# A change to a kernel

A Trainium2 kernel in raw Bass. Each change is traced through the code before it is run; then its result is given, and at the end why.

## The inputs

From the reference program:

~~~python
kernel_name = 'mk_xattn_ffn_d1_seqx_r8_81d914'
~~~

The reference program's inputs, by name, type and shape:

~~~text
x: float32 [8, 56, 128]
ctx_1024: float32 [8, 1500, 128]
mask_BxS_ik0: int32 [8, 56]
L0_xattn_Wq: float32 [128, 1024]
L0_xattn_Wkv: float32 [128, 2048]
L0_xattn_Wout: float32 [1024, 128]
L0_xattn_bout: float32 [128]
L0_ffn_w1: float32 [8, 128, 512]
L0_ffn_b1: float32 [8, 512]
L0_ffn_w2: float32 [8, 512, 128]
L0_ffn_b2: float32 [8, 128]
~~~

## The kernel

This version passes the check below.

~~~python
from contextlib import ExitStack
import concourse.bass as bass
from concourse import mybir
F32 = mybir.dt.float32
F32R = mybir.dt.float32r
I32 = mybir.dt.int32
ALU = mybir.AluOpType
ACT = mybir.ActivationFunctionType
AX = mybir.AxisListType
HEADS = 16
DIM_HEAD = 64
SCALE = DIM_HEAD ** -0.5
MASK_NEG = 1000000.0
LN_EPS = 1e-5
GELU_CUBIC = 0.044715
GELU_SLOPE = 2.0 * (2.0 / 3.141592653589793) ** 0.5
P = 128
class Batch:
    def __init__(self, i, off):
        self.i, self.off, self.parity = i, off, off % 2
    def at(self, c, k):
        if self.i is None:
            return c * self.off + k
        return self.i * (2 * c) + (c * self.off + k)
    def later(self, n):
        return Batch(self.i, self.off + n)
class Tally:
    def __init__(self, per_round, rounds):
        self.per_round, self.rounds, self.n, self.i, self.start = per_round, rounds, 0, None, 0
    def enter(self, i):
        self.i, self.start = i, self.n
    def leave(self):
        assert self.n - self.start == self.per_round, (self.n - self.start, self.per_round)
        self.i, self.n = None, self.start + self.per_round * self.rounds
    def value(self, n=None):
        n = self.n if n is None else n
        return n if self.i is None else self.i * self.per_round + n
    def add(self):
        self.n += 1
        return self.value()
def wait(eng, sem, value):
    if not isinstance(value, int) or value > 0:
        eng.wait_ge(sem, value)
def xattn_ffn(nc, x, ctx, ctx_t, mask_q, wq_t, wk_t, wv_t, w_out, b_out, w1, b1_t, w2, b2, out):
    B, N, D = x.shape
    M = ctx.shape[1]
    E, _, FF = w1.shape
    TM = 12
    MT = M // TM
    Q = HEADS * N
    QT = Q // P
    CH = Q // 2
    KM = 3
    MC = M // KM
    PAIRS = B // 2
    ROUNDS = PAIRS - 1
    FT = FF // P
    HP = HEADS // 2
    TOK = 64
    RING = 3
    assert D == P and MT * TM == M and QT * P == Q and MC * KM == M and E == B and TM % RING == 0
    MAX_AT = [(1, 1), (1, 2), (2, 0), (2, 1), (2, 2), (4, 1), (4, 2), (5, 0), (5, 1), (5, 2), (6, 0), (6, 2),
              (7, 0), (7, 1), (7, 2), (8, 1), (9, 0), (9, 1), (9, 2), (10, 0), (10, 1)]
    SUM_AT, Y_AT, ZT_AT, HID_AT, OUT_AT = (3, 0), (6, 1), (8, 0), (8, 2), (11, 2)
    SUM_DRAINED = (4, 0)
    FOLD_AT = [(3, 0), (3, 1), (3, 2), (4, 0)]
    assert len(MAX_AT) == QT * KM
    FIRST_JOBS = 4 + 1 + 2 * QT * KM + 4
    ROUND_JOBS = 2 * (QT * KM + 2) + 4
    with ExitStack() as stack:
        def sb(name, shape, dt=F32):
            return stack.enter_context(nc.sbuf_tensor(name, shape, dt))
        def sem(name):
            return stack.enter_context(nc.semaphore(name))
        ctx_raw = sb("ctx_raw", [P, TM, D])
        ctxt_raw = sb("ctxt_raw", [P, M])
        ctx_hi = sb("ctx_hi", [P, 2, TM, D], F32R)
        ctx_lo = sb("ctx_lo", [P, 2, TM, D], F32R)
        ctxt_hi = sb("ctxt_hi", [P, 2, M], F32R)
        ctxt_lo = sb("ctxt_lo", [P, 2, M], F32R)
        qk = sb("qk", [P, B, Q])
        qk_hi = sb("qk_hi", [P, 2, Q], F32R)
        qk_lo = sb("qk_lo", [P, 2, Q], F32R)
        ex = sb("ex", [P, RING, Q])
        ex_hi = sb("ex_hi", [P, RING, Q], F32R)
        ex_lo = sb("ex_lo", [P, RING, Q], F32R)
        ex_sum = sb("ex_sum", [P, 2, Q])
        shift_diag = sb("shift_diag", [P, 2, QT, P], F32R)
        chunk_max = sb("chunk_max", [P, KM, QT])
        row_max = sb("row_max", [P, 3, QT])
        att = sb("att", [P, Q])
        log_sum = sb("log_sum", [P, Q])
        inv_sum = sb("inv_sum", [P, Q])
        att_n = sb("att_n", [P, HEADS, P])
        wqk_raw = ex[:, :, :].rearrange("p r q -> p (r q)")[:, 0:2 * HP * P].rearrange("p (w j d) -> p w j d", w=2, j=HP)
        wvo_raw = att_n[:, :, :].rearrange("p (w j) d -> p w j d", w=2)
        w_qk = sb("w_qk", [P, HEADS, P])
        w_vo = sb("w_vo", [P, HEADS, P])
        w1_sb = sb("w1_sb", [P, 2, FF])
        w2_sb = sb("w2_sb", [P, 2, FT, P])
        b1_sb = sb("b1_sb", [P, E * FT])
        b2_sb = sb("b2_sb", [P, PAIRS, D])
        bout_sb = sb("bout_sb", [P, D])
        x_tok = sb("x_tok", [P, PAIRS, D])
        xn_tok = log_sum[:, 0:PAIRS * D].rearrange("p (i d) -> p i d", d=D)
        xn_t = inv_sum[:, 0:PAIRS * P].rearrange("p (i n) -> p i n", n=P)
        stats = sb("stats", [P, PAIRS, 6])
        meanvar = sb("meanvar", [P, PAIRS, 2])
        veps = sb("veps", [P, PAIRS])
        logv = sb("logv", [P, PAIRS])
        rstd0 = sb("rstd0", [P, PAIRS])
        corr = sb("corr", [P, PAIRS])
        rstd = sb("rstd", [P, PAIRS])
        mask_sb = sb("mask_sb", [P, B * QT], I32)
        negpen = sb("negpen", [P, B * QT])
        x1 = sb("x1", [P, D])
        x2 = sb("x2", [P, D])
        z = sb("z", [P, D])
        z_t = sb("z_t", [P, P])
        hid = sb("hid", [P, 2 * FT, TOK])
        hid_u = sb("hid_u", [P, 2 * FT, TOK])
        hid_e = sb("hid_e", [P, 2 * FT, TOK])
        out_sb = sb("out_sb", [P, D])
        ident = sb("ident", [P, P])
        ident8 = sb("ident8", [P, P])
        ones = sb("ones", [P, P])
        ones_r = sb("ones_r", [P, P], F32R)
        ps_s = stack.enter_context(nc.psum_tensor("ps_s", [P, 2, 2, 512], F32))
        ps_a = stack.enter_context(nc.psum_tensor("ps_a", [P, 2, 512], F32))
        ps_x = stack.enter_context(nc.psum_tensor("ps_x", [P, 2, 512], F32))
        x_in, wqk_in, wvo_in, small_in = sem("x_in"), sem("wqk_in"), sem("wvo_in"), sem("small_in")
        ctxt_in, ctx_in, ffn_in, out_stored = sem("ctxt_in"), sem("ctx_in"), sem("ffn_in"), sem("out_stored")
        x_zeroed, const_step, ident_ready, xb_ready = sem("x_zeroed"), sem("const_step"), sem("ident_ready"), sem("xb_ready")
        xn_ready, att_n_zeroed, qk_filled, qk_drained = sem("xn_ready"), sem("att_n_zeroed"), sem("qk_filled"), sem("qk_drained")
        ctxt_hi_ready, ctxt_lo_ready = sem("ctxt_hi_ready"), sem("ctxt_lo_ready")
        ctx_hi_ready, ctx_lo_ready = sem("ctx_hi_ready"), sem("ctx_lo_ready")
        qk_hi_ready, qk_lo_ready = sem("qk_hi_ready"), sem("qk_lo_ready")
        shift_ready = sem("shift_ready")
        scores_ready, ex_ready, ex_hi_ready, ex_lo_ready = sem("scores_ready"), sem("ex_ready"), sem("ex_hi_ready"), sem("ex_lo_ready")
        ex_summed, pv_done, att_ready = sem("ex_summed"), sem("pv_done"), sem("att_ready")
        job_ready, job_free = sem("job_ready"), sem("job_free")
        inv_ready, att_n_ready = sem("inv_ready"), sem("att_n_ready")
        var_ready, rstd_ready, z_ready = sem("var_ready"), sem("rstd_ready"), sem("z_ready")
        gelu_in_ready, gelu_exp_ready, gelu_ready = sem("gelu_in_ready"), sem("gelu_exp_ready"), sem("gelu_ready")
        gelu_capped, sigmoid_ready = sem("gelu_capped"), sem("sigmoid_ready")
        vec_step, act_step = sem("vec_step"), sem("act_step")
        block = stack.enter_context(nc.Block())
        def half(t):
            return t.rearrange("p (c q) -> p c q", c=2)
        def new_jobs():
            return Tally(ROUND_JOBS, ROUNDS)
        @block.sync
        def _(sp):
            sp.dma_start(wqk_raw[:, 0], wq_t).then_inc(wqk_in, 16)
            sp.dma_start(wqk_raw[:, 1], wk_t).then_inc(wqk_in, 16)
            def load_batch(b):
                n = b.at(1, 0)
                wait(sp, ctxt_lo_ready, b.at(KM, 0))
                sp.dma_start(ctxt_raw[:, :], ctx_t[bass.ds(n, 1), :, :].rearrange("a d m -> d (a m)")).then_inc(ctxt_in, 16)
                wait(sp, ctx_lo_ready, b.at(KM, 0))
                sp.dma_start(ctx_raw[0:MT, :, :], ctx[bass.ds(n, 1), :, :].rearrange("a (t p) d -> p (a t) d", t=TM)).then_inc(ctx_in, 16)
            def load_experts(i):
                sp.dma_start(w1_sb[:, :, :], w1[bass.ds(i * 2, 2), :, :].rearrange("e d f -> d e f")).then_inc(ffn_in, 16)
                for e in range(2):
                    sp.dma_start(w2_sb[:, e, :, :], w2[bass.ds(i * 2 + e, 1), :, :].rearrange("a (t p) d -> p (a t) d", p=P)).then_inc(ffn_in, 16)
            def store_pair(i, drained):
                sp.wait_ge(job_free, drained)
                for e in range(2):
                    sp.dma_start(out[bass.ds(i * 2 + e, 1), :, :].rearrange("a n d -> (a n) d"),
                                 out_sb[TOK * e:TOK * e + N, :]).then_inc(out_stored, 16)
            load_batch(Batch(None, 0))
            sp.dma_start(mask_sb[:, :], mask_q).then_inc(small_in, 16)
            sp.dma_start(b1_sb[:, :], b1_t).then_inc(small_in, 16)
            sp.dma_start(b2_sb[:, :, :], b2).then_inc(small_in, 16)
            sp.dma_start(bout_sb[:, :], b_out).then_inc(small_in, 16)
            sp.dma_start(wvo_raw[:, 0], wv_t).then_inc(wvo_in, 16)
            sp.dma_start(wvo_raw[:, 1], w_out).then_inc(wvo_in, 16)
            load_experts(0)
            load_batch(Batch(None, 1))
            load_batch(Batch(None, 2))
            with sp.Fori(0, ROUNDS - 1) as i:
                load_batch(Batch(i, 3))
                load_batch(Batch(i, 4))
                store_pair(i, i * ROUND_JOBS + FIRST_JOBS + ROUND_JOBS)
                load_experts(i + 1)
            load_batch(Batch(None, B - 1))
            store_pair(ROUNDS - 1, FIRST_JOBS + ROUNDS * ROUND_JOBS)
            load_experts(ROUNDS)
            store_pair(ROUNDS, FIRST_JOBS + ROUNDS * ROUND_JOBS + 2 + 2 + 4)
            sp.wait_ge(out_stored, 32 * PAIRS)
        @block.tensor
        def _(pe):
            jobs = new_jobs()
            def job():
                wait(pe, job_free, jobs.value(jobs.n - 1))
                bank = jobs.n % 2
                jobs.add()
                return ps_x[:, bank, :]
            def fold_job(raw, n):
                j0, r = 4 * (n // 2), n % 2
                bank = job()
                if n == 0:
                    pe.wait_ge(wqk_in if raw is wqk_raw else wvo_in, 32)
                for j in range(j0, j0 + 4):
                    mm = nc.tensor.matmul(bank[:, (j - j0) * P:(j - j0 + 1) * P],
                                          raw[64 * r:64 * r + 64, 0, j, :], raw[64 * r:64 * r + 64, 1, j, :],
                                          start=True, stop=True)
                mm.then_inc(job_ready, 1)
            def scores(b, t, between):
                u = b.parity
                wait(pe, ex_hi_ready, b.at(TM, t - 1))
                if t == 0:
                    if b.i is None and b.off == 0:
                        pe.wait_ge(qk_drained, HEADS)
                    pe.wait_ge(ctxt_lo_ready, b.at(KM, KM))
                    pe.wait_ge(qk_lo_ready, b.at(2, 2))
                rows = slice(t * MT, (t + 1) * MT)
                chunks = [slice(c * CH, (c + 1) * CH) for c in range(2)]
                dst = [ps_s[0:MT, t % 2, c, 0:CH] for c in range(2)]
                for n, (a, q) in enumerate([(ctxt_hi, qk_hi), (ctxt_hi, qk_lo), (ctxt_lo, qk_hi)]):
                    if n == 2:
                        between()
                    for c in range(2):
                        nc.tensor.matmul(dst[c], a[:, u, rows], q[:, u, chunks[c]], start=(n == 0), stop=False)
                if t == 0:
                    pe.wait_ge(shift_ready, b.at(1, 1))
                diag = shift_diag[:, u, :, :].rearrange("p t q -> p (t q)")
                for c in range(2):
                    mm = nc.tensor.matmul(dst[c], ones_r[:, 0:MT], diag[:, chunks[c]], start=False, stop=True)
                mm.then_inc(scores_ready, 1)
            def probs_ctx(b, t, between=None):
                u = b.parity
                pe.wait_ge(ex_lo_ready, b.at(TM, t + 1))
                if t == 0:
                    pe.wait_ge(ctx_lo_ready, b.at(KM, KM))
                    wait(pe, att_ready, b.at(1, 0))
                terms = [(ctx_hi, ex_hi), (ctx_hi, ex_lo), (ctx_lo, ex_hi)]
                for n, (a, e) in enumerate(terms):
                    if n == 2 and between is not None:
                        between()
                    for c in range(2):
                        mm = nc.tensor.matmul(ps_a[:, c, 0:CH], a[0:MT, u, t, :], e[0:MT, t % RING, c * CH:(c + 1) * CH],
                                              start=(t == 0 and n == 0), stop=(t == TM - 1 and n == 2))
                mm.then_inc(pv_done, 1)
            def max_job(b, k, t):
                bank = job()
                u = b.parity
                nc.tensor.matmul(bank[:, 0:MC], qk_hi[:, u, t * P:(t + 1) * P], ctxt_hi[:, u, k * MC:(k + 1) * MC],
                                 start=True, stop=True).then_inc(job_ready, 1)
            def sum_jobs(b):
                pe.wait_ge(ex_summed, b.at(TM - 1, TM - 1))
                for c in range(2):
                    nc.tensor.matmul(job()[:, 0:CH], ones[0:MT, :], ex_sum[0:MT, b.parity, c * CH:(c + 1) * CH],
                                     start=True, stop=True).then_inc(job_ready, 1)
            def y_job(pair):
                bank = job()
                pe.wait_ge(att_n_ready, pair.at(1, 4))
                for h in range(HEADS):
                    mm = nc.tensor.matmul(bank[:, 0:D], att_n[:, h, :], w_vo[:, h, :], start=(h == 0), stop=(h == HEADS - 1))
                mm.then_inc(job_ready, 1)
            zt_drained = [None]
            def zt_job(pair):
                bank = job()
                pe.wait_ge(z_ready, pair.at_pair(1))
                nc.tensor.transpose(bank[:, 0:P], z[:, :], ident[:, :]).then_inc(job_ready, 1)
                zt_drained[0] = jobs.value()
            def hidden_job(pair):
                bank = job()
                pe.wait_ge(job_free, zt_drained[0])
                pe.wait_ge(ffn_in, pair.at_pair(1, 48))
                for e in range(2):
                    for f in range(FT):
                        g = e * FT + f
                        mm = nc.tensor.matmul(bank[:, g * TOK:(g + 1) * TOK], w1_sb[:, e, f * P:(f + 1) * P],
                                              z_t[:, e * TOK:(e + 1) * TOK], start=True, stop=True)
                mm.then_inc(job_ready, 1)
            def out_job(pair):
                bank = job()
                pe.wait_ge(gelu_ready, pair.at_pair(1))
                for e in range(2):
                    for f in range(FT):
                        mm = nc.tensor.matmul(bank[e * TOK:(e + 1) * TOK, 0:D], hid[:, e * FT + f, :], w2_sb[:, e, f, :],
                                              start=(f == 0), stop=(f == FT - 1))
                mm.then_inc(job_ready, 1)
            def iteration(b, prepare=True, pair=None):
                def jobs_at(at):
                    if b.off == 0 and at in FOLD_AT:
                        fold_job(wvo_raw, FOLD_AT.index(at))
                    if b.off > 0 and at == SUM_AT:
                        sum_jobs(b.later(-1))
                    if prepare and at in MAX_AT:
                        k, t = divmod(MAX_AT.index(at), QT)
                        if t == 0:
                            pe.wait_ge(ctxt_hi_ready, b.later(1).at(KM, k + 1))
                        if (k, t) == (0, 0):
                            pe.wait_ge(qk_hi_ready, b.later(1).at(1, 0))
                        max_job(b.later(1), k, t)
                    if pair is not None:
                        for place, do in ((Y_AT, y_job), (ZT_AT, zt_job), (HID_AT, hidden_job), (OUT_AT, out_job)):
                            if at == place:
                                do(pair)
                for t in range(TM):
                    scores(b, t, lambda: jobs_at((t, 0)))
                    jobs_at((t, 1))
                    if t >= 2:
                        probs_ctx(b, t - 2, lambda: jobs_at((t, 2)))
                    elif b.off > 0:
                        probs_ctx(b.later(-1), TM - 2 + t, lambda: jobs_at((t, 2)))
                    else:
                        jobs_at((t, 2))
            for n in range(4):
                fold_job(wqk_raw, n)
            bank = job()
            pe.wait_ge(xn_ready, 1)
            pe.wait_ge(ident_ready, 1)
            for i in range(PAIRS):
                mm = nc.tensor.transpose(bank[:, i * P:(i + 1) * P], xn_tok[:, i, :], ident[:, :])
            mm.then_inc(job_ready, 1)
            pe.wait_ge(job_free, jobs.value())
            maxima = 0
            for h in range(HEADS + 1):
                if h < HEADS:
                    wait(pe, qk_drained, h - 3)
                    nc.tensor.matmul(ps_s[:, h // 2 % 2, h % 2, 0:B * N].rearrange("p (b n) -> p b n", b=B), w_qk[:, h, :],
                                     xn_t[:, :, :].rearrange("p i (e n) -> p (i e) n", e=2)[:, :, 0:N],
                                     start=True, stop=True).then_inc(qk_filled, 1)
                for _ in range(2 if h < HEADS else QT * KM):
                    t, k = divmod(maxima, KM)
                    if t < QT and (t + 1) * P <= h * N:
                        pe.wait_ge(qk_drained, -(-(t + 1) * P // N))
                        if maxima == 0:
                            pe.wait_ge(ctxt_hi_ready, KM)
                        max_job(Batch(None, 0), k, t)
                        maxima += 1
            iteration(Batch(None, 0))
            with pe.Fori(0, ROUNDS) as i:
                jobs.enter(i)
                iteration(Batch(i, 1))
                iteration(Batch(i, 2), pair=Pair(i))
            jobs.leave()
            last = Batch(None, B - 1)
            iteration(last, prepare=False)
            for t in range(TM - 2, TM):
                probs_ctx(last, t)
            sum_jobs(last)
            pair = Pair(None, ROUNDS)
            y_job(pair)
            zt_job(pair)
            hidden_job(pair)
            out_job(pair)
        @block.scalar
        def _(act):
            jobs = new_jobs()
            steps = Tally(2 * 2 + 1 + 1, ROUNDS)
            def exponentials(b, t):
                slot = t % RING
                src = ps_s[0:MT, t % 2, :, 0:CH]
                act.wait_ge(scores_ready, b.at(TM, t + 1))
                wait(act, ex_lo_ready, b.at(TM, t - RING + 1))
                wait(act, ex_summed, b.at(TM - 1, max(t - RING, 1)) if t >= RING else b.at(TM - 1, t - RING + 1))
                nc.scalar.activation(half(ex[0:MT, slot, :]), src, ACT.Exp, scale=SCALE).then_inc(ex_ready, 1)
                wait(act, pv_done, b.at(TM, t - RING + 1))
                nc.scalar.activation(half(ex_hi[0:MT, slot, :]), src, ACT.Exp, scale=SCALE).then_inc(ex_hi_ready, 1)
            def ctxt_hi_chunk(b, k):
                act.wait_ge(ctxt_in, b.at(16, 16))
                nc.scalar.copy(ctxt_hi[:, b.parity, k * MC:(k + 1) * MC], ctxt_raw[:, k * MC:(k + 1) * MC]).then_inc(ctxt_hi_ready, 1)
            def ctx_hi_chunk(b, k):
                act.wait_ge(ctx_in, b.at(16, 16))
                tiles = slice(k * TM // KM, (k + 1) * TM // KM)
                nc.scalar.copy(ctx_hi[0:MT, b.parity, tiles, :], ctx_raw[0:MT, tiles, :]).then_inc(ctx_hi_ready, 1)
            def qk_hi_part(b):
                src = qk[:, b.off, :] if b.i is None else qk[:, bass.ds(b.at(1, 0), 1), :].rearrange("p a q -> p (a q)")
                nc.scalar.copy(qk_hi[:, b.parity, :], src).then_inc(qk_hi_ready, 1)
            def att_out(b):
                act.wait_ge(pv_done, b.at(TM, TM))
                wait(act, att_n_ready, b.at(2, 0))
                nc.scalar.copy(half(att[:, :]), ps_a[:, :, 0:CH]).then_inc(att_ready, 1)
            def inverse_sums(b):
                for c in range(2):
                    n = jobs.n
                    jobs.add()
                    cols = slice(c * CH, (c + 1) * CH)
                    act.wait_ge(job_ready, jobs.value(n + 1))
                    if c == 0:
                        wait(act, att_n_ready, b.at(2, 0))
                    nc.scalar.activation(log_sum[:, cols], ps_x[:, n % 2, 0:CH], ACT.Ln).then_inc(act_step, 1)
                    act.wait_ge(act_step, steps.add())
                    nc.scalar.activation(inv_sum[:, cols], log_sum[:, cols], ACT.Exp, scale=-1.0).then_inc(inv_ready, 1)
            def inverse_std(n, value):
                act.wait_ge(var_ready, value)
                nc.scalar.activation(logv[:, 0:n], veps[:, 0:n], ACT.Ln).then_inc(act_step, 1)
                act.wait_ge(act_step, steps.add())
                nc.scalar.activation(rstd0[:, 0:n], logv[:, 0:n], ACT.Exp, scale=-0.5).then_inc(rstd_ready, 1)
            def gelu_exp(pair):
                act.wait_ge(gelu_in_ready, pair.at_pair(1))
                nc.scalar.activation(hid_e[:, :, :], hid_u[:, :, :], ACT.Exp, scale=-GELU_SLOPE).then_inc(gelu_exp_ready, 1)
            def gelu_sigmoid(pair):
                act.wait_ge(gelu_capped, pair.at_pair(1))
                nc.scalar.activation(hid_e[:, :, :], hid_u[:, :, :], ACT.Ln, bias=1.0).then_inc(act_step, 1)
                act.wait_ge(act_step, steps.add())
                nc.scalar.activation(hid_u[:, :, :], hid_e[:, :, :], ACT.Exp, scale=-1.0).then_inc(sigmoid_ready, 1)
            def iteration(b, prepare=True, pair=None):
                for t in range(TM):
                    if t == SUM_AT[0] and b.off > 0:
                        jobs.n += sum(at < SUM_AT for at in MAX_AT) if prepare else 0
                        inverse_sums(b.later(-1))
                        jobs.n += sum(at > SUM_AT for at in MAX_AT) if prepare else 0
                        jobs.n += 4 if pair is not None else 0
                    if pair is not None:
                        if t == Y_AT[0] + 1:
                            inverse_std(1, pair.at_pair(2))
                        if t == HID_AT[0] + 2:
                            gelu_exp(pair)
                        if t == HID_AT[0] + 3:
                            gelu_sigmoid(pair)
                    exponentials(b, t)
                    if prepare and t == 0:
                        qk_hi_part(b.later(1))
                    if t == 1 and b.off > 0:
                        att_out(b.later(-1))
                    if prepare and t < KM:
                        ctxt_hi_chunk(b.later(1), t)
                    if prepare and 6 <= t < 6 + KM:
                        ctx_hi_chunk(b.later(1), t - 6)
            pair_x = x.rearrange("(i e) n d -> e n i d", e=2)
            act.wait_ge(x_zeroed, 1)
            for e in range(2):
                act.dma_start(x_tok[TOK * e:TOK * e + N, :, :], pair_x[e]).then_inc(x_in, 16)
            nc.scalar.preload_act_table_set("natural_log_exp_and_others")
            inverse_std(PAIRS, 1)
            for k in range(KM):
                ctxt_hi_chunk(Batch(None, 0), k)
            for h in range(HEADS):
                act.wait_ge(qk_filled, h + 1)
                src = ps_s[:, h // 2 % 2, h % 2, 0:B * N]
                nc.scalar.copy(qk[:, :, h * N:(h + 1) * N], src.rearrange("p (b n) -> p b n", b=B))
                last = nc.scalar.copy(qk_hi[:, 0, h * N:(h + 1) * N], src[:, 0:N])
                last.then_inc(qk_drained, 1)
            for k in range(KM):
                ctx_hi_chunk(Batch(None, 0), k)
            jobs.n = FIRST_JOBS
            iteration(Batch(None, 0))
            with act.Fori(0, ROUNDS) as i:
                jobs.enter(i)
                steps.enter(i)
                iteration(Batch(i, 1))
                iteration(Batch(i, 2), pair=Pair(i))
            jobs.leave()
            steps.leave()
            last = Batch(None, B - 1)
            iteration(last, prepare=False)
            att_out(last)
            inverse_sums(last)
            pair = Pair(None, ROUNDS)
            inverse_std(1, pair.at_pair(2))
            gelu_exp(pair)
            gelu_sigmoid(pair)
        @block.vector
        def _(dve):
            jobs = new_jobs()
            steps = Tally(2 * (3 + 2) + 2 + 4 + 1, ROUNDS)
            def step(ins):
                ins.then_inc(vec_step, 1)
                dve.wait_ge(vec_step, steps.add())
            def filled():
                n = jobs.n
                dve.wait_ge(job_ready, jobs.value(n + 1))
                jobs.add()
                return ps_x[:, n % 2, :]
            def lo_part(b, t):
                slot = t % RING
                dve.wait_ge(ex_hi_ready, b.at(TM, t + 1))
                wait(dve, pv_done, b.at(TM, t - RING + 1))
                nc.vector.tensor_tensor(ex_lo[0:MT, slot, :], ex[0:MT, slot, :], ex_hi[0:MT, slot, :].bitcast(F32),
                                        ALU.subtract).then_inc(ex_lo_ready, 1)
            def max_part(k, t):
                nc.vector.tensor_reduce(chunk_max[:, k, t:t + 1], filled()[:, 0:MC], AX.X, ALU.max).then_inc(job_free, 1)
            def shifts(b):
                dve.wait_ge(job_free, jobs.value())
                step(nc.vector.tensor_reduce(row_max[:, 0, :], chunk_max[:, :, :].rearrange("p k t -> p t k"), AX.X, ALU.max))
                pen = negpen[:, b.off * QT:(b.off + 1) * QT] if b.i is None else negpen[:, bass.ds(b.at(QT, 0), QT)]
                step(nc.vector.scalar_tensor_tensor(out=row_max[:, 1, :], in0=row_max[:, 0, :], scalar=SCALE, in1=pen,
                                                    op0=ALU.mult, op1=ALU.add))
                step(nc.vector.scalar_tensor_tensor(out=row_max[:, 2, :], in0=row_max[:, 1, :], scalar=-1.0, in1=pen,
                                                    op0=ALU.mult, op1=ALU.add))
                nc.vector.tensor_tensor(shift_diag[:, b.parity, :, :],
                                        ident8[:, :].unsqueeze(1).to_broadcast([P, QT, P]),
                                        row_max[:, 2, :].unsqueeze(2).to_broadcast([P, QT, P]), ALU.mult).then_inc(shift_ready, 1)
            def normalise_att(b):
                for c in range(2):
                    bank = filled()
                    cols = slice(c * CH, (c + 1) * CH)
                    dve.wait_ge(inv_ready, b.at(2, c + 1))
                    nc.vector.tensor_tensor(log_sum[:, cols], bank[:, 0:CH], inv_sum[:, cols], ALU.mult).then_inc(job_free, 1)
                    dve.wait_ge(job_free, jobs.value())
                    step(nc.vector.scalar_tensor_tensor(out=inv_sum[:, cols], in0=log_sum[:, cols], scalar=2.0, in1=inv_sum[:, cols],
                                                        op0=ALU.subtract, op1=ALU.mult, reverse0=True))
                    if c == 0:
                        dve.wait_ge(att_ready, b.at(1, 1))
                    heads = slice(c * HP, (c + 1) * HP)
                    nc.vector.tensor_tensor(att_n[:, heads, TOK * b.parity:TOK * b.parity + N],
                                            att[:, cols].rearrange("p (h n) -> p h n", n=N),
                                            inv_sum[:, cols].rearrange("p (h n) -> p h n", n=N), ALU.mult).then_inc(att_n_ready, 1)
            def refine_rstd(n, value):
                dve.wait_ge(rstd_ready, value)
                step(nc.vector.tensor_tensor(corr[:, 0:n], veps[:, 0:n], rstd0[:, 0:n], ALU.mult))
                step(nc.vector.tensor_tensor(rstd[:, 0:n], corr[:, 0:n], rstd0[:, 0:n], ALU.mult))
                step(nc.vector.tensor_scalar(corr[:, 0:n], rstd[:, 0:n], -0.5, 1.5, ALU.mult, ALU.add))
                step(nc.vector.tensor_tensor(rstd[:, 0:n], corr[:, 0:n], rstd0[:, 0:n], ALU.mult))
            def residual(pair):
                bank = filled()
                nc.vector.tensor_tensor(x1[:, :], bank[:, 0:D], pair.pick(x_tok), ALU.add).then_inc(job_free, 1)
                dve.wait_ge(job_free, jobs.value())
                step(nc.vector.bn_stats(stats[:, 0, :], x1[:, :]))
                nc.vector.tensor_tensor(x2[:, :], x1[:, :], pair.pick(b2_sb), ALU.add)
                step(nc.vector.bn_aggr(meanvar[:, 0, :], stats[:, 0, :]))
                nc.vector.tensor_scalar(veps[:, 0:1], meanvar[:, 0, 1:2], LN_EPS, None, ALU.add).then_inc(var_ready, 1)
            def normalise(pair):
                refine_rstd(1, pair.at_pair(2))
                nc.vector.tensor_scalar(z[:, :], x1[:, :], meanvar[:, 0, 0:1], rstd[:, 0:1], ALU.subtract, ALU.mult).then_inc(z_ready, 1)
            def z_transposed():
                nc.vector.tensor_copy(z_t[:, :], filled()[:, 0:P]).then_inc(job_free, 1)
            def hidden(pair):
                bank = filled()
                n = 2 * FT
                b1 = b1_sb[:, pair.off * n:(pair.off + 1) * n] if pair.i is None else b1_sb[:, bass.ds(pair.i * n, n)]
                nc.vector.tensor_tensor(hid[:, :, :], bank.rearrange("p (g n) -> p g n", n=TOK),
                                        b1.unsqueeze(2).to_broadcast([P, n, TOK]), ALU.add).then_inc(job_free, 1)
                dve.wait_ge(job_free, jobs.value())
                step(nc.vector.scalar_tensor_tensor(out=hid_e[:, :, :], in0=hid[:, :, :], scalar=GELU_CUBIC, in1=hid[:, :, :],
                                                    op0=ALU.mult, op1=ALU.mult))
                nc.vector.scalar_tensor_tensor(out=hid_u[:, :, :], in0=hid_e[:, :, :], scalar=1.0, in1=hid[:, :, :],
                                               op0=ALU.add, op1=ALU.mult).then_inc(gelu_in_ready, 1)
            def gelu_cap(pair):
                dve.wait_ge(gelu_exp_ready, pair.at_pair(1))
                nc.vector.tensor_scalar(hid_u[:, :, :], hid_e[:, :, :], 2.0 ** 63, None, ALU.min).then_inc(gelu_capped, 1)
            def gelu(pair):
                dve.wait_ge(sigmoid_ready, pair.at_pair(1))
                nc.vector.tensor_tensor(hid[:, :, :], hid[:, :, :], hid_u[:, :, :], ALU.mult).then_inc(gelu_ready, 1)
            def output(pair):
                wait(dve, out_stored, pair.at_pair(0, 32))
                nc.vector.tensor_tensor(out_sb[:, :], filled()[:, 0:D], x2[:, :], ALU.add).then_inc(job_free, 1)
            def folded(dst, n):
                w = dst[:, :, :].rearrange("p (j r) d -> p r j d", r=2)[:, n % 2, 4 * (n // 2):4 * (n // 2) + 4, :]
                nc.vector.tensor_copy(w, filled().rearrange("p (j d) -> p j d", d=P)).then_inc(job_free, 1)
            def iteration(b, prepare=True, pair=None):
                def drain(at):
                    if b.off == 0 and at in FOLD_AT:
                        folded(w_vo, FOLD_AT.index(at))
                    if b.off > 0 and at == SUM_DRAINED:
                        normalise_att(b.later(-1))
                    if prepare and at in MAX_AT:
                        max_part(*divmod(MAX_AT.index(at), QT))
                    if pair is not None:
                        if at == Y_AT:
                            residual(pair)
                        if at == ZT_AT:
                            z_transposed()
                        if at == HID_AT:
                            hidden(pair)
                        if at == OUT_AT:
                            output(pair)
                for t in range(TM):
                    drain((t, 0))
                    if t > 0:
                        lo_part(b, t - 1)
                    elif b.off > 0:
                        lo_part(b.later(-1), TM - 1)
                    if pair is not None:
                        if t == ZT_AT[0] - 1:
                            normalise(pair)
                        if t == HID_AT[0] + 2:
                            gelu_cap(pair)
                        if t == HID_AT[0] + 3:
                            gelu(pair)
                    if prepare and t == TM - 1:
                        shifts(b.later(1))
                    drain((t, 1))
                    drain((t, 2))
            nc.vector.memset(x_tok[:, :, :], 0.0).then_inc(x_zeroed, 1)
            step(nc.vector.memset(ones[:, :], 1.0))
            step(nc.vector.tensor_copy(ones_r[:, :], ones[:, :]))
            dve.wait_ge(x_in, 32)
            for i in range(PAIRS):
                nc.vector.bn_stats(stats[:, i, :], x_tok[:, i, :]).then_inc(vec_step, 1)
                steps.add()
            dve.wait_ge(vec_step, steps.value())
            for i in range(PAIRS):
                nc.vector.bn_aggr(meanvar[:, i, :], stats[:, i, :]).then_inc(vec_step, 1)
                steps.add()
            dve.wait_ge(vec_step, steps.value())
            nc.vector.tensor_scalar(veps[:, 0:PAIRS], meanvar[:, :, 1], LN_EPS, None, ALU.add).then_inc(var_ready, 1)
            refine_rstd(PAIRS, 1)
            for i in range(PAIRS):
                nc.vector.tensor_scalar(xn_tok[:, i, :], x_tok[:, i, :], meanvar[:, i, 0:1], rstd[:, i:i + 1],
                                        ALU.subtract, ALU.mult).then_inc(vec_step, 1)
                steps.add()
            dve.wait_ge(vec_step, steps.value())
            dve.wait_ge(ident_ready, 1)
            nc.vector.tensor_scalar(ident8[:, :], ident[:, :], 1.0 / SCALE, None, ALU.mult).then_inc(xn_ready, 1)
            for n in range(4):
                folded(w_qk, n)
            nc.vector.tensor_copy(xn_t[:, :, :].rearrange("p i q -> p (i q)"), filled()).then_inc(job_free, 1)
            dve.wait_ge(small_in, 64)
            step(nc.vector.tensor_scalar(negpen[:, :], mask_sb[:, :], MASK_NEG, -MASK_NEG, ALU.mult, ALU.add))
            for i in range(PAIRS):
                ins = nc.vector.tensor_tensor(x_tok[:, i, :], x_tok[:, i, :], bout_sb[:, :], ALU.add)
                ins.then_inc(vec_step, 1)
                steps.add()
            dve.wait_ge(vec_step, steps.value())
            for t in range(QT):
                for k in range(KM):
                    max_part(k, t)
            shifts(Batch(None, 0))
            iteration(Batch(None, 0))
            dve.wait_ge(att_n_zeroed, 1)
            with dve.Fori(0, ROUNDS) as i:
                jobs.enter(i)
                steps.enter(i)
                iteration(Batch(i, 1))
                iteration(Batch(i, 2), pair=Pair(i))
            jobs.leave()
            steps.leave()
            last = Batch(None, B - 1)
            iteration(last, prepare=False)
            lo_part(last, TM - 1)
            normalise_att(last)
            pair = Pair(None, ROUNDS)
            residual(pair)
            normalise(pair)
            z_transposed()
            hidden(pair)
            gelu_cap(pair)
            gelu(pair)
            output(pair)
        @block.gpsimd
        def _(pool):
            def add_tile(b, t):
                pool.wait_ge(ex_ready, b.at(TM, t + 1))
                dst = ex_sum[0:MT, b.parity, :]
                left = ex[0:MT, 0, :] if t == 1 else dst
                if t > 1:
                    pool.wait_ge(ex_summed, b.at(TM - 1, t - 1))
                nc.gpsimd.tensor_tensor(dst, left, ex[0:MT, t % RING, :], ALU.add).then_inc(ex_summed, 1)
            def qk_lo_chunk(b, c):
                if b.i is None and b.off == 0:
                    pool.wait_ge(qk_drained, HP * (c + 1))
                else:
                    pool.wait_ge(qk_hi_ready, b.at(1, 0))
                cols = slice(c * CH, (c + 1) * CH)
                src = qk[:, b.off, cols] if b.i is None else qk[:, bass.ds(b.at(1, 0), 1), cols].rearrange("p a q -> p (a q)")
                nc.gpsimd.tensor_tensor(qk_lo[:, b.parity, cols], src, qk_hi[:, b.parity, cols].bitcast(F32),
                                        ALU.subtract).then_inc(qk_lo_ready, 1)
            def ctxt_lo_chunk(b, k):
                pool.wait_ge(ctxt_hi_ready, b.at(KM, k + 1))
                cols = slice(k * MC, (k + 1) * MC)
                nc.gpsimd.tensor_tensor(ctxt_lo[:, b.parity, cols], ctxt_raw[:, cols], ctxt_hi[:, b.parity, cols].bitcast(F32),
                                        ALU.subtract).then_inc(ctxt_lo_ready, 1)
            def ctx_lo_chunk(b, k):
                pool.wait_ge(ctx_hi_ready, b.at(KM, k + 1))
                tiles = slice(k * TM // KM, (k + 1) * TM // KM)
                nc.gpsimd.tensor_tensor(ctx_lo[0:MT, b.parity, tiles, :], ctx_raw[0:MT, tiles, :],
                                        ctx_hi[0:MT, b.parity, tiles, :].bitcast(F32), ALU.subtract).then_inc(ctx_lo_ready, 1)
            def iteration(b, prepare=True):
                for t in range(TM):
                    if t > 0:
                        add_tile(b, t)
                    if prepare and t in (1, 2):
                        qk_lo_chunk(b.later(1), t - 1)
                    if prepare and 3 <= t < 3 + KM:
                        ctxt_lo_chunk(b.later(1), t - 3)
                    if prepare and 8 <= t < 8 + KM:
                        ctx_lo_chunk(b.later(1), t - 8)
            nc.gpsimd.memset(ident[:, :], 0.0).then_inc(const_step, 1)
            pool.wait_ge(const_step, 1)
            nc.gpsimd.affine_select(out=ident[:, :], in_=ident[:, :], compare_op=ALU.not_equal, fill=1.0, base=0,
                                    pattern=[[-1, P]], channel_multiplier=1).then_inc(ident_ready, 1)
            for k in range(KM):
                ctxt_lo_chunk(Batch(None, 0), k)
            for c in range(2):
                qk_lo_chunk(Batch(None, 0), c)
            for k in range(KM):
                ctx_lo_chunk(Batch(None, 0), k)
            iteration(Batch(None, 0))
            pool.wait_ge(job_free, FIRST_JOBS - sum(at > FOLD_AT[-1] for at in MAX_AT))
            nc.gpsimd.memset(att_n[:, :, :], 0.0).then_inc(att_n_zeroed, 1)
            with pool.Fori(0, ROUNDS) as i:
                iteration(Batch(i, 1))
                iteration(Batch(i, 2))
            iteration(Batch(None, B - 1), prepare=False)
class Pair:
    def __init__(self, i, off=0):
        self.i, self.off = i, off
    def at_pair(self, k, c=1):
        return (self.off + k) * c if self.i is None else self.i * c + k * c
    def at(self, c, k):
        return self.off * 4 + k if self.i is None else self.i * 4 + k
    def pick(self, t):
        return t[:, self.off, :] if self.i is None else t[:, bass.ds(self.i, 1), :].rearrange("p a d -> p (a d)")
def kernel(x, ctx_1024, mask_BxS_ik0, L0_xattn_Wq, L0_xattn_Wkv, L0_xattn_Wout, L0_xattn_bout,
           L0_ffn_w1, L0_ffn_b1, L0_ffn_w2, L0_ffn_b2):
    import numpy as np
    import concourse.bacc as bacc
    from concourse.bass_utils import run_bass_kernel_spmd
    x, ctx, mask, wq, wkv, wout, bout, w1, b1, w2, b2 = (
        np.asarray(a) for a in (x, ctx_1024, mask_BxS_ik0, L0_xattn_Wq, L0_xattn_Wkv, L0_xattn_Wout, L0_xattn_bout,
                                L0_ffn_w1, L0_ffn_b1, L0_ffn_w2, L0_ffn_b2))
    B, N, D = x.shape
    inner = wq.shape[1]
    tok = 64
    by_pairs = lambda w: w.reshape(inner // P, P, D).transpose(1, 0, 2)
    mask_q = np.tile(mask, (1, HEADS)).reshape(B, -1, P).transpose(2, 0, 1).reshape(P, -1)
    b2_tok = np.zeros((P, B // 2, D), b2.dtype)
    for e in range(2):
        b2_tok[tok * e:tok * e + tok] = b2[e::2][None]
    arrays = {
        "x": x, "ctx": ctx, "ctx_t": ctx.transpose(0, 2, 1), "mask_q": mask_q,
        "wq_t": by_pairs(wq.T), "wk_t": by_pairs(wkv[:, :inner].T), "wv_t": by_pairs(wkv[:, inner:].T), "w_out": by_pairs(wout),
        "b_out": np.broadcast_to(bout[None], (P, D)),
        "w1": w1, "b1_t": b1.reshape(-1, P).T, "w2": w2, "b2": b2_tok,
    }
    arrays = {f"in_{k}": np.ascontiguousarray(a) for k, a in arrays.items()}
    nc = bacc.Bacc("TRN2", target_bir_lowering=False, num_devices=1)
    args = [nc.dram_tensor(k, a.shape, mybir.dt.from_np(a.dtype), kind="ExternalInput").ap() for k, a in arrays.items()]
    out = nc.dram_tensor("out_y", (B, N, D), F32, kind="ExternalOutput").ap()
    xattn_ffn(nc, *args, out)
    r = run_bass_kernel_spmd(nc, [arrays], core_ids=[0])
    return r.results[0]["out_y"]
~~~

## The check

Each version is built for the chip and then run in the instruction-level simulator with its race detector on. The run must end, and the outputs must be finite and agree with the reference within bounds. A version can fail by a data race, a semaphore race, a deadlock, NaN or inf, wrong values, a read of memory that it has not written, or a refusal by the build. The simulator fills memory that was never written with NaN and refuses most reads of bytes that still belong to an earlier tile. The race detector takes semaphore waits and drains, with what follows from them, as order. Queue order serves between TensorE's matmuls and transposes, except in the row-tile case below; on another engine it does not order a compute instruction's write after an earlier compute instruction's read, whatever the distance. It also counts as data races, when nothing orders them, two engines on one PSUM bank and 32-partition quadrant, reads included; two matmuls from different row tiles of one tiling mode into one bank and quadrant; and two Pool instructions in which different Q7 cores both read or both write the same 16 partitions, the cores being counted from each operand's start partition. A wait on an engine's compute instruction covers its earlier compute instructions. Most reads of SBUF or PSUM bytes last written under another tensor's name are refused, padding included.

## Change 1, to the kernel above

~~~diff
--- before.py
+++ after.py
@@ -64,9 +64,11 @@
     SUM_AT, Y_AT, ZT_AT, HID_AT, OUT_AT = (3, 0), (6, 1), (8, 0), (8, 2), (11, 2)
     SUM_DRAINED = (4, 0)
     FOLD_AT = [(3, 0), (3, 1), (3, 2), (4, 0)]
-    assert len(MAX_AT) == QT * KM
-    FIRST_JOBS = 4 + 1 + 2 * QT * KM + 4
-    ROUND_JOBS = 2 * (QT * KM + 2) + 4
+    SHIFT_AT = (0, 1)
+    SEEDED = TM - 2
+    assert len(MAX_AT) == QT * KM and SHIFT_AT < min(MAX_AT)
+    FIRST_JOBS = 4 + 1 + 2 * QT * KM + 2 + 4
+    ROUND_JOBS = 2 * (QT * KM + 2 + 2) + 4
     with ExitStack() as stack:
         def sb(name, shape, dt=F32):
             return stack.enter_context(nc.sbuf_tensor(name, shape, dt))
@@ -85,7 +87,8 @@
         ex_hi = sb("ex_hi", [P, RING, Q], F32R)
         ex_lo = sb("ex_lo", [P, RING, Q], F32R)
         ex_sum = sb("ex_sum", [P, 2, Q])
-        shift_diag = sb("shift_diag", [P, 2, QT, P], F32R)
+        shift_diag = sb("shift_diag", [P, QT, P], F32R)
+        shift_row = sb("shift_row", [P, Q])
         chunk_max = sb("chunk_max", [P, KM, QT])
         row_max = sb("row_max", [P, 3, QT])
         att = sb("att", [P, Q])
@@ -135,7 +138,7 @@
         ctxt_hi_ready, ctxt_lo_ready = sem("ctxt_hi_ready"), sem("ctxt_lo_ready")
         ctx_hi_ready, ctx_lo_ready = sem("ctx_hi_ready"), sem("ctx_lo_ready")
         qk_hi_ready, qk_lo_ready = sem("qk_hi_ready"), sem("qk_lo_ready")
-        shift_ready = sem("shift_ready")
+        shift_ready, seeded = sem("shift_ready"), sem("seeded")
         scores_ready, ex_ready, ex_hi_ready, ex_lo_ready = sem("scores_ready"), sem("ex_ready"), sem("ex_hi_ready"), sem("ex_lo_ready")
         ex_summed, pv_done, att_ready = sem("ex_summed"), sem("pv_done"), sem("att_ready")
         job_ready, job_free = sem("job_ready"), sem("job_free")
@@ -186,7 +189,7 @@
             load_batch(Batch(None, B - 1))
             store_pair(ROUNDS - 1, FIRST_JOBS + ROUNDS * ROUND_JOBS)
             load_experts(ROUNDS)
-            store_pair(ROUNDS, FIRST_JOBS + ROUNDS * ROUND_JOBS + 2 + 2 + 4)
+            store_pair(ROUNDS, FIRST_JOBS + ROUNDS * ROUND_JOBS + 2 + 2 + 2 + 4)
             sp.wait_ge(out_stored, 32 * PAIRS)
         @block.tensor
         def _(pe):
@@ -208,7 +211,11 @@
                 mm.then_inc(job_ready, 1)
             def scores(b, t, between):
                 u = b.parity
-                wait(pe, ex_hi_ready, b.at(TM, t - 1))
+                seed = t >= 2
+                if seed:
+                    pe.wait_ge(seeded, b.at(SEEDED, t - 1))
+                else:
+                    wait(pe, ex_hi_ready, b.at(TM, t - 1))
                 if t == 0:
                     if b.i is None and b.off == 0:
                         pe.wait_ge(qk_drained, HEADS)
@@ -221,13 +228,16 @@
                     if n == 2:
                         between()
                     for c in range(2):
-                        nc.tensor.matmul(dst[c], a[:, u, rows], q[:, u, chunks[c]], start=(n == 0), stop=False)
-                if t == 0:
+                        mm = nc.tensor.matmul(dst[c], a[:, u, rows], q[:, u, chunks[c]], start=(n == 0 and not seed),
+                                              stop=(n == 2 and seed), skip_group_check=seed)
+                if not seed:
                     pe.wait_ge(shift_ready, b.at(1, 1))
-                diag = shift_diag[:, u, :, :].rearrange("p t q -> p (t q)")
-                for c in range(2):
-                    mm = nc.tensor.matmul(dst[c], ones_r[:, 0:MT], diag[:, chunks[c]], start=False, stop=True)
+                    for c in range(2):
+                        mm = shift_rows(dst[c], MT, c, start=False)
                 mm.then_inc(scores_ready, 1)
+            def shift_rows(dst, rows, c, start):
+                diag = shift_diag[:, :, :].rearrange("p t q -> p (t q)")
+                return nc.tensor.matmul(dst, ones_r[:, 0:rows], diag[:, c * CH:(c + 1) * CH], start=start, stop=True)
             def probs_ctx(b, t, between=None):
                 u = b.parity
                 pe.wait_ge(ex_lo_ready, b.at(TM, t + 1))
@@ -284,6 +294,9 @@
                 mm.then_inc(job_ready, 1)
             def iteration(b, prepare=True, pair=None):
                 def jobs_at(at):
+                    if at == SHIFT_AT:
+                        for c in range(2):
+                            shift_rows(job()[:, 0:CH], P, c, start=True).then_inc(job_ready, 1)
                     if b.off == 0 and at in FOLD_AT:
                         fold_job(wvo_raw, FOLD_AT.index(at))
                     if b.off > 0 and at == SUM_AT:
@@ -361,6 +374,11 @@
                 nc.scalar.activation(half(ex[0:MT, slot, :]), src, ACT.Exp, scale=SCALE).then_inc(ex_ready, 1)
                 wait(act, pv_done, b.at(TM, t - RING + 1))
                 nc.scalar.activation(half(ex_hi[0:MT, slot, :]), src, ACT.Exp, scale=SCALE).then_inc(ex_hi_ready, 1)
+            def seed(b, t):
+                act.wait_ge(ex_hi_ready, b.at(TM, t - 1))
+                if t == 2:
+                    act.wait_ge(job_free, jobs.value())
+                nc.scalar.copy(ps_s[0:MT, t % 2, :, 0:CH], half(shift_row[0:MT, :])).then_inc(seeded, 1)
             def ctxt_hi_chunk(b, k):
                 act.wait_ge(ctxt_in, b.at(16, 16))
                 nc.scalar.copy(ctxt_hi[:, b.parity, k * MC:(k + 1) * MC], ctxt_raw[:, k * MC:(k + 1) * MC]).then_inc(ctxt_hi_ready, 1)
@@ -401,6 +419,8 @@
                 nc.scalar.activation(hid_u[:, :, :], hid_e[:, :, :], ACT.Exp, scale=-1.0).then_inc(sigmoid_ready, 1)
             def iteration(b, prepare=True, pair=None):
                 for t in range(TM):
+                    if t == 0:
+                        jobs.n += 2
                     if t == SUM_AT[0] and b.off > 0:
                         jobs.n += sum(at < SUM_AT for at in MAX_AT) if prepare else 0
                         inverse_sums(b.later(-1))
@@ -422,6 +442,8 @@
                         ctxt_hi_chunk(b.later(1), t)
                     if prepare and 6 <= t < 6 + KM:
                         ctx_hi_chunk(b.later(1), t - 6)
+                    if t + 2 < TM:
+                        seed(b, t + 2)
             pair_x = x.rearrange("(i e) n d -> e n i d", e=2)
             act.wait_ge(x_zeroed, 1)
             for e in range(2):
@@ -438,8 +460,9 @@
                 last.then_inc(qk_drained, 1)
             for k in range(KM):
                 ctx_hi_chunk(Batch(None, 0), k)
+            jobs.n = 4 + 1 + QT * KM
+            iteration(Batch(None, 0))
             jobs.n = FIRST_JOBS
-            iteration(Batch(None, 0))
             with act.Fori(0, ROUNDS) as i:
                 jobs.enter(i)
                 steps.enter(i)
@@ -483,7 +506,7 @@
                                                     op0=ALU.mult, op1=ALU.add))
                 step(nc.vector.scalar_tensor_tensor(out=row_max[:, 2, :], in0=row_max[:, 1, :], scalar=-1.0, in1=pen,
                                                     op0=ALU.mult, op1=ALU.add))
-                nc.vector.tensor_tensor(shift_diag[:, b.parity, :, :],
+                nc.vector.tensor_tensor(shift_diag[:, :, :],
                                         ident8[:, :].unsqueeze(1).to_broadcast([P, QT, P]),
                                         row_max[:, 2, :].unsqueeze(2).to_broadcast([P, QT, P]), ALU.mult).then_inc(shift_ready, 1)
             def normalise_att(b):
@@ -545,6 +568,10 @@
                 nc.vector.tensor_copy(w, filled().rearrange("p (j d) -> p j d", d=P)).then_inc(job_free, 1)
             def iteration(b, prepare=True, pair=None):
                 def drain(at):
+                    if at == SHIFT_AT:
+                        wait(dve, seeded, b.at(SEEDED, 0))
+                        for c in range(2):
+                            nc.vector.tensor_copy(shift_row[:, c * CH:(c + 1) * CH], filled()[:, 0:CH]).then_inc(job_free, 1)
                     if b.off == 0 and at in FOLD_AT:
                         folded(w_vo, FOLD_AT.index(at))
                     if b.off > 0 and at == SUM_DRAINED:
~~~

### Trace

Step 1. Hunks, in order.
- Constants: SHIFT_AT=(0,1), SEEDED=TM-2=10; FIRST_JOBS and ROUND_JOBS grow by 2 per iteration.
- shift_diag loses its parity axis; a new SBUF tensor shift_row [P,Q].
- New semaphore seeded.
- Final store_pair threshold gains 2.
- PE scores: for t>=2 waits seeded, omits start=True and the shift matmul; t=0,1 keep the shift matmul through shift_rows.
- PE jobs_at: two extra ps_x jobs at (0,1).
- ACT: seed() copies shift_row into ps_s; jobs.n gains 2 at t=0; the starting jobs.n is rearranged.
- DVE: shifts writes the single shift_diag; drain copies ps_x into shift_row.

Step 2. Numbers. MAX_AT has 21 entries with KM=3, so QT=7, Q=896, CH=448, N=56. folded takes a whole 512-column bank and the x transpose fills PAIRS*128 columns into the same kind of copy, so PAIRS=4, B=8, ROUNDS=3. MT does not decide what follows. SBUF: shift_diag loses 7*128*4=3584 bytes, shift_row adds 896*4=3584. The net change is zero.

Step 3. Job counts. PE batch 0: 4 folds + 1 transpose + 21 maxima = 26, then 2 shift jobs (27th and 28th), then 21 maxima and 4 folds, in all 53. FIRST_JOBS = 4+1+42+2+4 = 53. A round is 2*(21+2+2)+4 = 54 = ROUND_JOBS, an even number, so static bank parity stays right across trips. DVE counts through filled(): the same sequence. ACT: `jobs.n = 4 + 1 + QT * KM` = 26, plus 2 = 28, which is what seed(0,2) awaits on job_free. Then jobs.n = 53 before the loop. Inside: +2, then 5 maxima before (3,0), 2 sums, 16 maxima: 25, then 25+4. The assert in leave sees 54. Pool's wait is 53 minus the 16 maxima after (4,0) = 37 = 26+2+5 maxima+4 folds; that is the last fold. Store at the end: shift 2, sums of batch 6 2, sums of last 2, pair 4. All agree.

Step 4. Does a matmul without start really add onto an ACT-written seed? The Trainium skill's PSUM page warns that ScalarE writes do not touch the written-bits, and that a non-zero seed is safe only where the bits are set. For t=0 and t=1 of each batch, `start=(n == 0 and not seed)` is True in banks (0,c) and (1,c), over columns 0:448 and rows 0:MT. Those matmuls clear the bank and then set the bits on exactly these columns and quadrants. No later start hits ps_s until the next batch's t=0; the seeds for t=2..11 use the same rows and columns. The bits are therefore set and every term adds. The last (t=11) is the same as t=3. The earlier qk projection is followed by a fresh start at batch 0, t=0. `skip_group_check=seed` covers the reopened group, and stop falls at n==2 for both c. The value is the sum.

Step 5. Is the seed the right number? shift_rows(P rows) multiplies ones_r by the diagonal: each output row holds diag[q,t,q] alone, already an F32R value, so shift_row equals what t=0,1 add directly. Only the fp32 adding order differs. Layout: half(shift_row[0:MT]) is [MT,2,448], matching ps_s[0:MT, t%2, :, 0:CH]. ACT may write fp32 to PSUM, which the PSUM page allows; the instruction spans two banks, as the exponentials already do on reading.

Step 6. Order on ps_s. seed(b,t) runs after `act.wait_ge(ex_hi_ready, b.at(TM, t - 1))`. For t=2 that is 1: both exponentials of tile 0 have finished reading. Their own scores_ready wait covers PE's writes to that bank. PE waits `seeded >= b.at(SEEDED, t - 1)`: t=2 needs 1, t=11 needs 10; seed number t-1 is tile t's. Loop trip: Batch(i,1) gives 20i+10+(t-1), consistent with ten seeds per batch. Next batch: scores(b+1,0) needs 12(b+1)-1 ex_hi increments, i.e. tile 10 read; its bank is no longer seeded, as seeds end at t=9 of ACT's loop. While ACT seeds parity 0, PE can only be in parity 1. No bank is shared at one time.

Step 7. Can single-buffered shift_diag be overwritten early? shifts(b+1) runs on DVE at t=11 of iteration b. The last PE reads of the old contents are scores(b,1). DVE has waited on job_ready for the max job at (10,1), which PE issues later; matmuls complete in program order and a wait on one covers earlier ones. Readers of the new contents: scores(b+1,0) waits shift_ready before its shift matmul, the shift jobs come behind it, and scores(b+1,1) waits too. prepare=False performs no shifts. This is ordered.

Step 8. shift_row. DVE writes it at (0,1) after `wait(dve, seeded, b.at(SEEDED, 0))`, which is all ten reads of the previous batch; for batch 0 the wait is skipped with no earlier reader. ACT reads it after job_free reaches the second copy's count, and later seeds follow that wait on the same engine. Every column 0:896 is written by the two halves before the first read.

Step 9. Deadlock: can ACT's new wait in seed(b,2) close a cycle? It needs DVE's copies, which need lo_part(b-1,11) and the PE shift jobs. lo_part(b-1,11) needs ex_hi for tile 11 (ACT, earlier iteration) and pv_done 9 (probs_ctx(b-1,8), issued at PE t=10). PE's second shift job needs the previous iteration's last job freed. With a pair that is OUT at (11,2): output needs out_stored for the earlier pair, whose store SP issues after load_batch of Batch(i-1,4), requiring ctxt_lo and ctx_lo of batch 2i+1, prepared in iteration 2i, while output belongs to iteration 2i+2. gelu depends on ACT at t=11 ahead of exponentials(11), which does not need the next iteration. PE scores(b,0) and (b,1) need no seed. att_out(b-1) follows at ACT t=1 and needs probs_ctx(b-1,11), which PE issues at t=1 without a seed. PE's probs_ctx(b,0) at t=2 lies after scores(b,2), needing seed(b,2), which precedes att_out on ACT. In steady state seed(b,t+2) follows exponentials(b,t), whose waits are pv_done t-2 and ex_lo t-2; PE has issued those before scores(b,t+1). No cycle appears.

Step 10. Neighbours. The removed ex_hi_ready wait for t>=2 is replaced by seeded, which ACT raises behind that same ex_hi. The ps_x bank of shift jobs is read by DVE alone, and reuse waits job_free. seeded, job_free and ex_hi_ready each have one incrementing engine, so no wait can be met by a different increment. The operands of the new jobs are K=128, M=128, 448 columns: one bank, no differing row tile.

Step 11. Weighing. No fault was found. The riskiest new access is the non-zero ACT seed under a matmul without start; `start=(n == 0 and not seed)` at t=0,1 leaves the bits set and closes it. The remaining doubt lies in how the builder and simulator treat skip_group_check, which the printed lines do not show. The forecast is a pass.

Verdict before the run: it passes the check (chance of passing: 87 in 100).

### Result

The version passed the check.

## Why change 1 passed

A near version failed with a semaphore race:

~~~text
SemaphoreRace: DVE (I-3039) waits for semaphore $107 out_stored >= 96, which can be met by SP (I-147) (incremented it to 80), SP (I-148) (incremented it to 96) and also by SP (I-153) (incremented it to 112), SP (I-154) (incremented it to 128): on hardware the wait may pass after either.
~~~

From that version to this one:

~~~diff
--- before.py
+++ after.py
@@ -190,5 +190,5 @@
             store_pair(ROUNDS - 1, FIRST_JOBS + ROUNDS * ROUND_JOBS)
             load_experts(ROUNDS)
-            store_pair(ROUNDS, FIRST_JOBS + ROUNDS * ROUND_JOBS + 2 + 2 + 4)
+            store_pair(ROUNDS, FIRST_JOBS + ROUNDS * ROUND_JOBS + 2 + 2 + 2 + 4)
             sp.wait_ge(out_stored, 32 * PAIRS)
         @block.tensor
~~~

The near version broke the last store. Each iteration now adds two `ps_x` jobs, so the tail after the loop holds 2 shift jobs, 2 sums of the batch before, 2 sums of the last batch and 4 pair jobs, 10 in all. With FIRST_JOBS = 53 and three rounds of 54, the last `output` raises `job_free` to 225, which is what `+ 2 + 2 + 2 + 4` awaits.

The near version had `+ 2 + 2 + 4`, or 223: the `z_transposed` drain, two jobs before `output`. SP could then start the final stores while DVE had not passed `wait(dve, out_stored, pair.at_pair(0, 32))`, here 3 * 32 = 96. That is the message: I-147 and I-148 bring `out_stored` to 80 and 96, and I-153 and I-154 bring it to 112 and 128 without being ordered after the wait or after the increments that it counts.

At 225 the stores follow `output`'s own increment, hence also its wait. The deciding rule is the check's, as the message words it: a wait must not be open to increments that nothing orders after it or after the increments that it counts. By the code the early stores could also have sent an old `out_sb`; the message does not report that.

The non-zero seed holds because tiles 0 and 1 set the written-bits over the same columns and quadrants, as the Trainium skill's PSUM page requires.

The trace in hindsight. The forecast was right. Step 3 decided it: its tail list of 2, 2, 2 and 4 gives 10, so the last store awaits 215 + 10 = 225, the final `output`. It checked the count but did not say that the wait on `out_stored` depends on it. Step 9 is false in "whose waits are pv_done t-2 and ex_lo t-2": `exponentials` also waits on `scores_ready` and `ex_summed`, and `ex_lo_ready` is raised by DVE, so "PE has issued those" does not hold for it. Step 10's reason, one incrementing engine, is not enough as a rule: `out_stored` is raised only by DMAs that SP issues, and it raced in the near version. Step 11 left `skip_group_check` open, about the unseen builder; the run settles that the build and the simulator accept it here, and nothing about the chip. QT = 7 and PAIRS = 4 were inferred in step 2; the message's 96 and 128 fit four pairs.

To carry over. When a change adds jobs to a shared running count, recount every fixed threshold on that count, the tail after the loop included, and check that a store's threshold reaches the increment of the instruction that fills its buffer.
